# A change to a kernel

A Trainium2 kernel in raw Bass. Each change is traced through the code before it is run; then its result is given, and at the end why.

## The inputs

From the reference program:

~~~python
kernel_name = 'mk_vit_tower_postln_d4_tok_img256_r4_822c09'
~~~

The reference program's inputs, by name, type and shape:

~~~text
x: float32 [16, 3, 96, 96]
L0_tok_W: float32 [64, 768]
L0_tok_b: float32 [64]
L0_attn_ln_w: float32 [64]
L0_attn_ln_b: float32 [64]
L0_attn_Wu: float32 [64, 128]
L0_attn_bu: float32 [128]
L0_attn_Wv: float32 [64, 128]
L0_attn_bv: float32 [128]
L0_attn_Wbase: float32 [64, 128]
L0_attn_bbase: float32 [128]
L0_attn_q_w: float32 [1, 128]
L0_attn_q_b: float32 [1, 128]
L0_attn_k_w: float32 [1, 128]
L0_attn_k_b: float32 [1, 128]
L0_attn_w_rel: float32 [2047]
L0_attn_Wo: float32 [128, 64]
L0_attn_bo: float32 [64]
L0_ffn_gate_w: float32 [64, 8]
L0_ffn_gate_b: float32 [8]
L0_ffn_w1: float32 [8, 64, 256]
L0_ffn_b1: float32 [8, 256]
L0_ffn_w2: float32 [8, 256, 64]
L0_ffn_b2: float32 [8, 64]
L1_attn_nu_log: float32 [64]
L1_attn_theta_log: float32 [64]
L1_attn_gamma_log: float32 [64]
L1_attn_B_re: float32 [64, 64]
L1_attn_B_im: float32 [64, 64]
L1_attn_C_re: float32 [64, 64]
L1_attn_C_im: float32 [64, 64]
L1_ffn_router_w: float32 [8, 64]
L1_ffn_w1: float32 [8, 64, 64]
L1_ffn_b1: float32 [8, 64]
L1_ffn_w2: float32 [8, 64, 64]
L1_ffn_b2: float32 [8, 64]
L2_attn_Wq: float32 [64, 64]
L2_attn_Wk: float32 [64, 64]
L2_attn_Wv: float32 [64, 64]
L2_attn_Wo: float32 [64, 64]
L2_ffn_gamma: float32 [64]
L2_ffn_beta: float32 [64]
L2_ffn_Wr: float32 [64, 8]
L2_ffn_br: float32 [8]
L2_ffn_W1: float32 [8, 64, 128]
L2_ffn_b1: float32 [8, 128]
L2_ffn_W2: float32 [8, 128, 64]
L2_ffn_b2: float32 [8, 64]
L3_attn_W: float32 [64, 64]
L3_ffn_W1: float32 [64, 256]
L3_ffn_b1: float32 [256]
L3_ffn_Wg: float32 [256, 8]
L3_ffn_bg: float32 [8]
L3_ffn_Wd: float32 [8, 256, 64]
L3_ffn_bd: float32 [8, 64]
~~~

## The kernel

This version passes the check below. Parts that the changes do not touch are left out, as marked.

~~~python
from contextlib import ExitStack
import numpy as np
import concourse.bass as bass
from concourse import mybir
ALU = mybir.AluOpType
ACT = mybir.ActivationFunctionType
AX = mybir.AxisListType.X
F32 = mybir.dt.float32
BF16 = mybir.dt.bfloat16
I32 = mybir.dt.int32
P = 128
IMAGES, SIDE, PATCH, CHANNELS = 16, 96, 16, 3
POS = (SIDE // PATCH) ** 2
TOK = IMAGES * POS
D = 64
HALF = TOK // 2
TT, NT = 96, HALF // 96
PER = IMAGES // 2
IN_K = CHANNELS * PATCH * PATCH // P
E = 8
CAP = -(-5 * TOK // (4 * E))
# ... lines 22 to 24 left out
QT = 5
LAST, HALF_KEYS = QT - 1, POS // 2
SCORE_UNITS = [(j, g) for j in (0, 1) for g in range(j + 1)] + [(LAST, s) for s in range(3)] \
    + [(j, g) for j in (2, 3) for g in range(j + 1)]
FT = 5
NEG = -1.0e30
EPS = 1e-5
FMAX = 3.4028234e38
PI = float(np.pi)
WIDTHS = [
    ("tok_w", IN_K * D), ("tok_b_row", P), ("bv_row", P), ("ln_w", 1), ("ln_b", 1),
    ("nu", 1), ("theta", 1), ("gamma_log", 1),
# ... lines 37 to 43 stand in the diff
    ("router_w", 2 * E), ("b1_1", E // 2), ("w1_1", E // 2 * P),
    ("wq2", P), ("wk", P), ("wv2", D),
# ... lines 46 to 53 left out
WCOLS = _at
# ... lines 55 to 68 stand in the diff
    BOFF[_name] = (_at, _at + _w)
# ... lines 70 to 91 stand in the diff
        S = {n: ctx.enter_context(nc.semaphore(n)) for n in SEMS}
        X = sb("patch_sb", [P, IN_K, TOK])
# ... lines 94 to 96 left out
        SL = sb("selectors", [P, SEL1 + SEL2], BF16)
        def w(name, rows=P, r0=0):
            a, b = OFF[name]
            return WT[r0:r0 + rows, a:b]
        def c(name, rows=P, r0=0):
            a, b = COFF[name]
            return CT[r0:r0 + rows, a:b]
        def cb(name, rows=P, r0=0):
            a, b = BOFF[name]
            return BT[r0:r0 + rows, a:b]
        HP = sb("h", [P, HALF])
        XN = sb("xn", [P, HALF])
        XC = sb("centred", [P, HALF])
# ... lines 110 to 112 left out
        RS = sb("rstd", [TT, 4 * NT])
        eps = sb("eps", [P, 2])
        ones = sb("ones", [P, HALF])
        csum = sb("row_sums", [P, 32])
        U, B1, B2 = (sb(n, [P, TOK]) for n in ("u_sb", "base_sb", "base_sw_sb"))
        V = sb("v_sb", [P, 8, P])
        RT = sb("rope_tables", [P, 4, POS])
        QP, QS, KP, KS = (sb(n, [P, TOK]) for n in ("qp", "qs", "kp", "ks"))
        QF, KF = sb("q_rot", [P, TOK]), sb("k_rot", [P, TOK])
        ST, KT = sb("s_biased", [P, 8, POS]), sb("kernel_T", [P, 8, POS])
        UC = sb("u_ctx", [P, TOK])
        lg = sb("logits_sb", [P, 2 * NT, E])
        ex = sb("exp_sb", [P, 2 * NT, E])
        t8 = [sb(f"gate_tmp{i}", [P, 2 * NT, E]) for i in range(4)]
        m6 = [sb(f"gate_col{i}", [P, 2 * NT]) for i in range(6)]
        ohb = sb("onehot_bf", [TT, 2 * NT, E], BF16)
        comb = sb("combine", [P, 2 * NT, E])
        comb3 = sb("combine_parts", [TT, 2 * NT, 4 * E], BF16)
# ... lines 131 to 133 left out
        idle_in = sb("idle_operand", [P, 512], BF16)
# ... lines 135 to 143 stand in the diff
        tt1, tt2 = sb("lru_t1", [P, POS]), sb("lru_t2", [P, POS])
        Cin, Sin, Cout, Sout = (sb(n, [P, POS]) for n in ("rot_in_c", "rot_in_s", "rot_out_c", "rot_out_s"))
        rr = sb("decay", [P, TOK])
# ... lines 147 to 172 left out
        ET = sb("probs3_T", [POS, 8, P])
# ... lines 174 to 180 stand in the diff
        def pieces3(q):
            return ((0, D // 2), (D // 2, D)) if q >= FT - 2 else ((0, D),)
        def y3(q, a, b):
            bank = (4, 0, 1, 2, 3)[q] if a == 0 else {FT - 2: G + 1, FT - 1: MB}[q]
            return PS[0:64 if q == 0 else P, bank, 0:(b - a) * E]
        LT = sb("logits3_T", [P, P + 64])
        R = sb("residual", [P, FT, D])
# ... lines 188 to 190 left out
        PS = ctx.enter_context(nc.psum_tensor("ps", [P, 8, 512], F32))
        ZA, ZB, G, YB, MB = 0, 2, 4, 6, 7
        def two(bank, rows=P, r0=0):
            return PS[r0:r0 + rows, bank:bank + 2, 0:HALF]
        def flat2(bank, n, rows=P):
# ... lines 196 to 198 left out
        psY = PS[:, YB, 0:HALF]
        psVar = PS[0:TT, G, 0:2 * NT]
        psBC = PS[:, G + 1, 0:HALF]
        psBC2 = PS[:, G, 0:HALF]
        psL = PS[0:TT, MB, 0:2 * NT * E].rearrange("p (i e) -> p i e", e=E)
        psN = PS[0:TT, MB, 64:64 + 2 * NT * E].rearrange("p (i e) -> p i e", e=E)
        psCT = PS[0:8 * E, MB, 128:128 + HALF // 2].bitcast(BF16)
        def cols(t):
            return slice(t * TT, (t + 1) * TT)
        psQ = PS[:, ZB:ZB + 2, 0:320].rearrange("p h (j r) -> p h j r", j=QT)
        def slots(x):
            return x[:, :].rearrange("p (j h r) -> p h j r", j=QT, h=2)
        def key_rows(engine, part, h):
            at = 64 + part * IMAGES + h * PER
            engine.dma_start(KB[at:at + PER, :], kp3[:, part, h * NT * D:(h + 1) * NT * D]).then_inc(S["k_bcast"], 16)
# ... lines 214 to 217 left out
        def rows(h):
# ... lines 219 to 229 stand in the diff
            def load(group, sem):
                a, b = OFF[GROUPS[group][0]][0], OFF[GROUPS[group][1]][1]
                sp.dma_start(WT[:, a:b], weights[:, a:b]).then_inc(S[sem], 16)
            load("tok", "tok_w")
            for k in range(IN_K):
                sp.dma_start(X[:, k, :], patches[k]).then_inc(S[f"patch{k}"], 16)
            sp.dma_start(CT[:, :], consts).then_inc(S["const"], 16)
            load("a0", "w_a0")
# ... lines 238 to 243 stand in the diff
            load("r1", "w_r1")
            sp.dma_start(KB[112:120, :], maskk).then_inc(S["maskk"], 16)
            sp.wait_ge(S["zero3"], 3)
            sp.dma_start(BR[0:65:32, :], bias3).then_inc(S["bias3"], 16)
            for g in ("r2", "r3"):
                load(g, "w_" + g)
            for part in range(3):
                sp.wait_ge(S["k_parts"], part + 1)
                key_rows(sp, part, 0)
            for q in range(FT):
                if q < FT - 1:
                    sp.wait_ge(S["out_act"], q + 1)
                else:
                    sp.wait_ge(S["out_dve"], 1)
# ... lines 258 to 261 left out
                else:
                    at = ((q - 1) // 2) * HALF + ((q - 1) % 2) * P
                    sp.dma_start(out[at:at + P, :], O[:, q, :]).then_inc(S["stored"], 16)
            sp.wait_ge(S["stored"], 6 * 16)
        @block.gpsimd
        def _(pool):
            steps = [0]
            def link(ins):
                steps[0] += 1
# ... lines 271 to 277 stand in the diff
                     (REP[:, 1:QT, :, :], NEG), (REP[:, 0, :, 0:8], 3 * NEG), (REP[:, 0, :, 8:SPAD], NEG), (ss[:, :], 1.0)]
# ... lines 279 to 295 left out
            for n, (table, name) in enumerate((("rope_c", "k_w"), ("rope_s", "k_w_sw"), ("rope_c", "k_b"), ("rope_s", "k_b_sw"))):
# ... lines 297 to 303 stand in the diff
            link(pool.tensor_scalar(tt1[:, 0:1], par[:, 6:7], par[:, 6:7], -2.0, ALU.mult, ALU.mult))
            link(pool.tensor_scalar(ck[:, 1:2], tt1[:, 0:1], 1.0, None, ALU.add))
            known = 1
            while known < POS - 1:
# ... lines 308 to 316 left out
                link(pool.tensor_tensor(sk[:, new], sk[:, new], tt2[:, 0:n], ALU.add))
                known += n
            pool.tensor_scalar(Cin[:, :], ck[:, :], par[:, 3:4], None, ALU.mult).then_inc(S["lru_tab"], 1)
# ... lines 320 to 325 stand in the diff
                             cb("id2", 64).unsqueeze(1).to_broadcast([64, POS, D])).then_inc(S["idrep"], 1)
            pool.wait_ge(S["idrep"], 1)
            pool.tensor_copy(QB[64:120, :], cb("selk", 56, 64)).then_inc(S["idrep"], 1)
# ... lines 329 to 331 left out
            for a, b, keys in CUT:
                pool.wait_ge(S["topped"], b * HEADS)
                pool.tensor_tensor(SE[:, a:b, :, 0:keys].rearrange("p j h s -> p (j h) s"),
                                   SC[:, a:b, :, 0:keys].rearrange("p j h s -> p (j h) s"),
                                   top[:, a:b, :, 0].rearrange("p j h -> p (j h)").unsqueeze(2)
                                   .to_broadcast([P, (b - a) * HEADS, keys]), ALU.subtract).then_inc(S["sub2"], 1)
# ... lines 338 to 354 left out
        def _(pe):
            mm = pe.matmul
            def idle(n, bank):
                for _ in range(n):
                    mm(PS[:, bank, :], idle_in[:, 0:P], idle_in[:, :], start=True, stop=True)
# ... lines 360 to 366 left out
            def broadcast(dst, at):
                for t in range(NT):
                    for h in range(2):
                        last = mm(dst[rows(h), cols(t)], RS[:, at + 2 * t + h:at + 2 * t + h + 1].to_broadcast([TT, D]),
# ... lines 371 to 377 stand in the diff
                idle(2, bank)
            def residual(name, stop=False):
                mm(psY, c(name), HP[:, :], start=True, stop=stop, skip_group_check=True)
            def logits(n, src, weight):
                for t in range(NT):
# ... lines 383 to 392 stand in the diff
                        pe.wait_ge(S["act_out"], BASE[n] + ch - 1)
                    for h in range(2):
                        last = mm(PS[:, z + h, 0:HALF], w1[rows(h), ch, :], src[rows(h), :], start=True, stop=True)
                    last.then_inc(S["z_done"], 1)
                def gate(g, bank, after=None):
                    if after is not None:
                        pe.wait_ge(S["gated"], BASE[n] + after + 1)
                    for h in range(2):
                        last = mm(PS[:, bank + h, 0:HALF], sel[:, g, h, :], CT3[:, :], start=True, stop=True)
                    last.then_inc(S["gates"], 1)
                def down(ch):
                    pe.wait_ge(S["gated"], BASE[n] + ch + 1)
                    for h in range(2):
                        last = mm(PS[rows(h), YB, 0:HALF], w2[:, ch, :], HG[:, ch % GRING, h, :],
# ... lines 407 to 463 stand in the diff
                    bias2(False)
                    pe.wait_ge(S["act_out"], BASE[1] + 4)
# ... lines 466 to 469 left out
                else:
# ... lines 471 to 473 left out
                    pe.wait_ge(S["hp"], 6)
                    residual("ident")
                    pe.wait_ge(S["act_out"], BASE[2] + 7)
# ... lines 477 to 479 left out
                    pe.wait_ge(S["act_out"], BASE[2] + 8)
# ... lines 481 to 486 left out
                    down(3)
                    gate(6, ZB, 3)
# ... lines 489 to 494 stand in the diff
            pe.wait_ge(S["tok_w"], 16)
# ... lines 496 to 562 left out
            variance(1)
# ... lines 564 to 577 stand in the diff
            spread(2)
            pe.wait_ge(S["w_r1"], 16)
            pe.wait_ge(S["hp"], 3)
# ... lines 581 to 788 left out
        def _(act):
            steps = [0]
            def link(ins):
                steps[0] += 1
                ins.then_inc(S["act_step"], 1)
                act.wait_ge(S["act_step"], steps[0])
# ... lines 795 to 809 left out
            def hidden(n, func, chunk):
                for ch in chunk:
                    at = BASE[n] + ch
                    act.wait_ge(S["z_done"], at + 1)
                    if at >= RING:
                        act.wait_ge(S["gated"], at - RING + 1)
                    act.activation(HR[:, at % RING, :, :], two(ZA if ch % 2 == 0 else ZB), func,
                                   bias=w(f"b1_{n}")[:, ch:ch + 1]).then_inc(S["act_out"], 1)
# ... lines 818 to 831 left out
            act.activation(halves(B1[:, :]), two(ZA), ACT.Silu, bias=w("bbase")).then_inc(S["silu_base"], 1)
            act.wait_ge(S["proj_base_sw"], 1)
            act.activation(halves(B2[:, :]), two(G), ACT.Silu, bias=w("bbase_sw")).then_inc(S["silu_base"], 1)
# ... lines 835 to 841 left out
            act.wait_ge(S["proj_u"], 1)
# ... lines 843 to 854 stand in the diff
            act.wait_ge(S["w_r1"], 16)
            act.wait_ge(S["exp_in"], 2)
            act.activation(m6[2][0:TT, :], m6[1][0:TT, :], ACT.Tanh, scale=0.5).then_inc(S["exp_out"], 1)
# ... lines 858 to 865 left out
            act.activation(q2b[:, :], qres[0:64, :], ACT.Copy).then_inc(S["q_mid"], 1)
            act.activation(QA[64:128, :], qres[64:128, :], ACT.Copy).then_inc(S["q_low"], 1)
# ... lines 868 to 954 left out
        def _(dve):
            steps = [0]
            def step(ins):
                steps[0] += 1
                ins.then_inc(S["dve_step"], 1)
            def sync():
                dve.wait_ge(S["dve_step"], steps[0])
            def link(ins):
                step(ins)
                sync()
# ... lines 965 to 969 left out
            def variance(k):
                dve.wait_ge(S["sq"], k + 1)
                if k == 4:
                    dve.tensor_copy(in_strips(XC[:, :]), strips(psY)).then_inc(S["xc"], 1)
                else:
                    dve.tensor_copy(XC[:, :], psY).then_inc(S["xc"], 1)
                dve.wait_ge(S["sd"], k + 1 if k < 5 else k + 2)
                n = 4 * NT if k == 5 else 2 * NT
                dve.reciprocal(RS[:, 0:n], SD[0:TT, 0:n]).then_inc(S["rs"], 1)
            def normalise(k, dst, sem, spread=psBC):
                dve.wait_ge(S["bc"], k + 1 if k < 5 else k + 2)
                dve.tensor_tensor(dst, XC[:, :], spread, ALU.mult).then_inc(S[sem], 1)
            def col(x, p, n):
                return x[0:p, 0:n].unsqueeze(2).to_broadcast([p, n, E])
            def t_(x, p, n):
                return x[0:p, 0:n, :]
            def top_first(dst, score, best, tmp, mxi, p, n):
                link(dve.tensor_tensor(t_(tmp, p, n), t_(score, p, n), col(best, p, n), ALU.is_equal))
# ... lines 988 to 1002 stand in the diff
            def top2(n):
                p, k = TT, 2 * NT
                best, kept, first = t8[2], t8[3], t8[1]
# ... lines 1006 to 1008 left out
                dve.tensor_tensor(m6[1][0:p, :], best[0:p, :, 1], best[0:p, :, 0], ALU.subtract).then_inc(S["exp_in"], 1)
# ... lines 1010 to 1034 left out
                dve.tensor_tensor(comb3[:, :, E:4 * E].rearrange("p i (a e) -> p i a e", a=3),
                                  t_(best, p, k).unsqueeze(2).to_broadcast([p, k, 3, E]),
                                  tparts[:, :, :].rearrange("p a i -> p i a").unsqueeze(3).to_broadcast([p, k, 3, E]),
# ... lines 1038 to 1050 stand in the diff
            dve.memset(SL[:, :], 0.0).then_inc(S["rows_zero"], 1)
            dve.memset(CT3[:, :], 0.0).then_inc(S["rows_zero"], 1)
            dve.memset(CTF[:, :], 0.0).then_inc(S["rows_zero"], 1)
            dve.memset(comb3[:, :, 3 * E:4 * E], 0.0).then_inc(S["rows_zero"], 1)
# ... lines 1055 to 1065 left out
            dve.wait_ge(S["hp"], 1)
# ... lines 1067 to 1106 left out
            dve.scalar_tensor_tensor(cen, csum[:, 0:cen_n].unsqueeze(2).to_broadcast([P, cen_n, D]), -1.0 / D, cen,
                                     ALU.mult, ALU.add).then_inc(S["cen_c"], 1)
            def router(n, scaled):
                p, k = TT, 2 * NT
                dve.wait_ge(S["logits"], n + 1)
                if scaled is not None:
                    dve.wait_ge(S["rs"], scaled + 1)
# ... lines 1114 to 1117 left out
                if n == 2:
                    link(dve.tensor_tensor(lg[0:p, :, :], psL, RS[:, 2 * NT:4 * NT].unsqueeze(2).to_broadcast([p, k, E]),
                                           ALU.mult))
                    link(dve.tensor_tensor(lg[0:p, :, :], lg[0:p, :, :],
                                           BRC[:, :].unsqueeze(1).to_broadcast([p, k, E]), ALU.add))
            def in_order(x):
# ... lines 1124 to 1156 stand in the diff
            def by_image(ap):
# ... lines 1158 to 1183 left out
            dve.tensor_tensor(strips(HP[:, :]), in_strips(XC[:, :]), in_strips(psBC), ALU.mult).then_inc(S["hp"], 1)
# ... lines 1185 to 1327 left out
def _constants():
    cst = np.zeros((P, CCOLS), np.float32)
    bcs = np.zeros((P, BCOLS), np.float32)
    def put(dst, off, name, a, r0=0):
        s, e = off[name]
        dst[r0:r0 + a.shape[0], s:e] = a.reshape(a.shape[0], -1)
# ... lines 1334 to 1340 left out
    ang = (freq[:, None] * np.arange(POS)[None, :])
    put(cst, COFF, "rope_c", np.concatenate([np.cos(ang), np.cos(ang)]))
# ... lines 1343 to 1351 stand in the diff
    hit = (np.arange(IMAGES)[:, None] == image) & real
    diag = np.arange(8)[:, None] == own
# ... lines 1354 to 1356 left out
    put(bcs, BOFF, "selk", np.tile(hit, (3, 1)).astype(np.float32), 64)
# ... lines 1358 to 1366 left out
    sels = np.concatenate([sel1.reshape(8 * E, -1), sel2.reshape(8 * E, -1)], 1)
    bf = mybir.dt.np(BF16)
    return cst, bcs.astype(bf), sels.astype(bf), np.ascontiguousarray(mask).astype(bf)
def _pack(i):
    pk = np.zeros((P, WCOLS), np.float32)
    def put(name, a, r0=0):
        s, e = OFF[name]
        pk[r0:r0 + a.shape[0], s:e] = a.reshape(a.shape[0], -1)
    def col(name, a):
        put(name, a.reshape(-1, 1))
    def both(name, a):
        put(name, a)
        put(name, a, 64)
# ... lines 1380 to 1384 left out
    def over(name, a):
        put(name, np.tile(a.reshape(1, -1), (P, 1)))
# ... lines 1387 to 1389 left out
    put("tok_b_row", np.tile(i["L0_tok_b"], 2).reshape(1, -1))
# ... lines 1391 to 1406 left out
    at = np.arange(POS)
    both("bias_rel", i["L0_attn_w_rel"][MPE - 1 + at[:, None] - at[None, :]])
    put("Wo", i["L0_attn_Wo"])
    put("bo_row", np.tile(i["L0_attn_bo"], 2).reshape(1, -1))
    def parts(name, b2):
# ... lines 1412 to 1420 stand in the diff
    put("lru_c2", np.concatenate([ci, cr]))
    put("w2_1", i["L1_ffn_w2"].reshape(E // 2, P, D).transpose(1, 0, 2))
# ... lines 1423 to 1443 left out
    both("w1_3", i["L3_ffn_W1"])
    put("Wg", i["L3_ffn_Wg"].reshape(2, P, E).transpose(1, 0, 2))
# ... lines 1446 to 1451 stand in the diff
    i = {k: np.asarray(v) for k, v in inputs.items()}
    side = SIDE // PATCH
    x = i["x"].reshape(IMAGES, CHANNELS, side, PATCH, side, PATCH).transpose(1, 3, 5, 0, 2, 4)
    cst, bcs, sels, mask = _constants()
    arrays = {
        "patches": np.ascontiguousarray(x.reshape(IN_K, P, TOK)),
        "weights": _pack(i),
        "consts": cst,
# ... lines 1460 to 1465 stand in the diff
    args = [nc.dram_tensor(n, a.shape, mybir.dt.from_np(a.dtype), kind="ExternalInput").ap()
            for n, a in arrays.items()]
    scratch = nc.dram_tensor("k_scratch", (3, TOK, D), BF16, kind="Internal").ap()
# ... lines 1469 to 1472 left out
~~~

## The check

Each version is built for the chip and then run in the instruction-level simulator with its race detector on. The run must end, and the outputs must be finite and agree with the reference within bounds. A version can fail by a data race, a semaphore race, a deadlock, NaN or inf, wrong values, a read of memory that it has not written, or a refusal by the build. The simulator fills memory that was never written with NaN and refuses most reads of bytes that still belong to an earlier tile.

## Change 1, to the kernel above

~~~diff
--- before.py
+++ after.py
@@ -37,7 +37,7 @@
     ("bu", 1), ("bbase", 1), ("bbase_sw", 1),
     ("q_w", 1), ("q_b", 1), ("q_w_sw", 1), ("q_b_sw", 1), ("k_w", 1), ("k_b", 1), ("k_w_sw", 1), ("k_b_sw", 1),
     ("Wu", P), ("Wbase", P), ("Wbase_sw", P), ("Wv", P), ("bias_rel", POS), ("Wo", D), ("bo_row", P),
-    ("gate_w", 2 * E), ("gb0", E), ("b1_0", 2 * E), ("b2_0", P), ("w1_0", 2 * E * P),
+    ("gate_w", 2 * E), ("gb0", E), ("w1_0", E * P),
     ("w2_0", 2 * E * D),
     ("lru_c1", D), ("lru_c2", D), ("w2_1", E // 2 * D), ("b2_1", P), ("wo2", P), ("w2_2", E * D), ("b2_2", P),
     ("lru_b1", P), ("lru_b2", P),
@@ -55,14 +55,14 @@
 GROUPS = {"tok": ("tok_w", "gamma_log"), "a0": ("bu", "bo_row"), "f0": ("gate_w", "w1_0"), "f0b": ("w2_0", "w2_0"),
           "cen": ("lru_c1", "b2_2"), "r1": ("lru_b1", "w1_1"), "r2": ("wq2", "w1_2"), "r3": ("W3", "Wd")}
 CONST_WIDTHS = [("ident", P), ("ident2", P), ("centre", P), ("mean", 2), ("rope_c", POS), ("rope_s", POS), ("sign", 1),
-                ("first", E)]
+                ("first", E), ("slot_id", E)]
 COFF = {}
 _at = 0
 for _name, _w in CONST_WIDTHS:
     COFF[_name] = (_at, _at + _w)
     _at += _w
 CCOLS = _at
-BCONST_WIDTHS = [("ones_tri", 2 * TT), ("ident", P), ("id2", D), ("selk", (QT + 1) * P)]
+BCONST_WIDTHS = [("ones_tri", 2 * TT), ("ident", P), ("id2", D), ("selk", (QT + 1) * P), ("slot_base", 2 * NT * E)]
 BOFF = {}
 _at = 0
 for _name, _w in BCONST_WIDTHS:
@@ -70,22 +70,28 @@
     _at += _w
 BCOLS = _at
 SEL1, SEL2 = 2 * E * P, E * P
+SLOT_STEP = 1024
+SAT = 3.3895313892515355e38
+SQ_SCALE = 2.0 ** -80
+SQ_SAT = (SAT * SQ_SCALE) ** 2 * (1 - 1e-6)
 SEMS = """tok_w const bconst sels maskk patch0 patch1 patch2 patch3 patch4 patch5
 w_a0 w_f0 w_f0b w_cen w_r1 w_r2 w_r3
 zero3 rows_c wo_c cen_c wr_gam wr_bet_mm wr_bet rows_zero still topped replaced filled idrep
+iota0 rows0 x0_t x0_ready slot slot_b slot_in disp_dve disp_pool xd_done xd_dve xd_act z0 h0_dve h0_act ys_done ys_in
+put_dve put_pool gate0 gate0_b gate0_in back over
 acc sq xc var sd rs bc hp xn
 dve_step act_step pool_step
 lru_exp lru_ang lru_sin lru_tab
 proj_base proj_base_sw proj_v proj_u silu_base silu_v silu_u rope_tab rope_in q_ready k_ready qk_done kern_ready ctx_done uc_ready
 logits exp_in exp_out onehot counted comb_split comb_turned comb_t ctf_ready gates z_done act_out gated y_done
-guard_read guarded
+guarded
 lru_u lru_w
 k_done q_done v2_done q_hi q_rest q_mid q_low q_parts k_parts k_bcast v2_ready score_mm score_red late_keys late_keys_in top_in top_out top_sum sub2 exp2_out norm2
 prob2 prob2_t prob2_copied ctx2_done ctx2_ready
 x3_done x3_ready s3_done h3_t h3_copied exp3_in exp3_out p3_ready p3_t p3_copied0 p3_copied1
 h3_ready y3_done comb3_done wd_c logits3_T logits3_in bias3 bias3_c bias3_split hres hres_in tile3 ss
 out_act out_dve stored""".split()
-def tower(nc, patches, weights, consts, bconsts, sels, maskk, bias3, scratch, out):
+def tower(nc, patches, weights, consts, bconsts, sels, maskk, iota, rows0, bias3, scratch, out):
     with ExitStack() as ctx:
         def sb(name, shape, dt=F32):
             return ctx.enter_context(nc.sbuf_tensor(name, shape, dt))
@@ -135,9 +141,23 @@
         RING, GRING = 8, 4
         HR = sb("hidden", [P, RING, 2, HALF])
         HG = sb("hidden_gated", [P, GRING, 2, HALF])
-        RY = sb("guard_y", [P, HALF])
+        DT = HR[0:CAP, :, :, :]
+        IN_X, SLOTS = 4, E * CAP
+        x_flat, g_flat = X[:, :, :].rearrange("p k t -> p (k t)"), HG[:, :, :, :].rearrange("p g h n -> p (g h n)")
+        DS = [x_flat[0:TT, i * SLOTS:(i + 1) * SLOTS] for i in range(IN_X)] \
+            + [g_flat[0:TT, i * SLOTS:(i + 1) * SLOTS] for i in range(2 * NT - IN_X)]
+        IO = sb("slot_iota", [TT, SLOTS])
+        BR0 = sb("bias0_rows", [33, E * D])
+        XK = sb("x0_tok", [TT, 2 * NT, D])
+        slot = sb("slot_of_token", [TT, 2 * NT])
+        SLB = KP[:, :].rearrange("p (h n) -> p h n", h=2)
+        XD = sb("x0_slots", [P, SLOTS // 2])
+        HD = [[x[:, 0:4 * CAP] for x in pair] for pair in ((U, B1), (B2, UC))]
+        YP, YN = (x[0:CAP, 0:E * D].rearrange("p (s g f) -> p s g f", s=2, g=2) for x in (KS, QP))
+        YS = QF[0:CAP, 0:E * D].rearrange("p (e d) -> p e d", d=D)
+        PB, RQ = QS[:, 0:HALF], QS[:, HALF:TOK]
+        RY, RX = sb("guard_y", [P, HALF]), sb("limits_y", [P, HALF])
         nf = sb("nonfinite", [P, HALF], I32)
-        np_, nm = sb("plus_inf", [P, HALF]), sb("minus_inf", [P, HALF])
         par = sb("lru_par", [P, 8])
         kint = sb("lru_turns", [P, 1], I32)
         ck, sk = sb("lru_cos", [P, POS]), sb("lru_sin_sb", [P, POS])
@@ -174,7 +194,7 @@
         HB = sb("h_by_image", [POS, PER, P])
         HH = HR[:, 0:2, :, :].rearrange("p c h n -> p c (h n)")
         BR = sb("bias3_rows", [65, E * D])
-        BT3, BR3 = sb("bias3_bf", [65, E * D], BF16), sb("bias3_rest", [65, E * D])
+        BT3, BR3 = sb("bias3_bf", [65, E * D], BF16), KF[0:65, 0:E * D]
         BD3 = sb("bias3_parts", [65, E * D], BF16)
         one3 = sb("ones_bf", [65, P], BF16)
         YM = X[:, :, :].rearrange("p k t -> p (k t)")[:, 0:FT * (E + 1) * D].rearrange("p (i d e) -> p i d e", e=E + 1, d=D)
@@ -219,11 +239,24 @@
             return slice(h * 64, h * 64 + 64)
         def img(b):
             return (b % 2) * 64, b // 2
-        FFN = {0: (2 * E, lambda ch: ch // 2), 1: (E // 2, lambda ch: ch), 2: (E, lambda ch: ch)}
-        BASE = {0: 0, 1: 2 * E, 2: 2 * E + E // 2}
-        GBASE = {0: 0, 1: E, 2: E + E // 2}
-        CHUNKS = 2 * E + E // 2 + E
-        GATE_AT = {0: [G] * (2 * E - 4) + [ZA] * 2 + [ZB] * 2, 1: [G, ZA, ZB, G], 2: [G, ZA, G, ZB, ZA, G, ZB, ZA]}
+        FFN = {1: E // 2, 2: E}
+        BASE = {1: 0, 2: E // 2}
+        CHUNKS = E // 2 + E
+        GATE_AT = {1: [G, ZA, ZB, G], 2: [G, ZA, G, ZB, ZA, G, ZB, ZA]}
+        PUT_DVE, PUT_POOL = [0, 1, 4, 3, 6], [5, 2, 7]
+        POOL_TILE = 2 * NT - 1
+        def putter(e):
+            return ("put_dve", PUT_DVE.index(e) + 1) if e in PUT_DVE else ("put_pool", PUT_POOL.index(e) + 1)
+        def staged(x):
+            return x.rearrange("p (g s f) -> p s g f", g=2, s=2)
+        psD = PS[:, G, 0:SLOTS // 2]
+        psS = PS[0:CAP, MB, 0:E * D]
+        psBack = PS[:, G, 0:HALF]
+        def token_ids():
+            return SLB[0:CAP, :, :].rearrange("p h n -> p (h n)")
+        def put_rows(engine, e):
+            return engine.tensor_scalar(DT[:, e, :, :].rearrange("p h n -> p (h n)"), token_ids(),
+                                        c("slot_id", CAP)[:, e:e + 1], None, ALU.is_equal)
         block = ctx.enter_context(nc.Block())
         @block.sync
         def _(sp):
@@ -238,6 +271,9 @@
             load("cen", "w_cen")
             load("f0", "w_f0")
             sp.dma_start(BT[:, :], bconsts).then_inc(S["bconst"], 16)
+            sp.dma_start(IO[:, :], iota).then_inc(S["iota0"], 16)
+            sp.dma_start(BR0[0:4, :], rows0[0:4, :]).then_inc(S["rows0"], 16)
+            sp.dma_start(BR0[32:33, :], rows0[4:5, :]).then_inc(S["rows0"], 16)
             sp.wait_ge(S["rows_zero"], 4)
             sp.dma_start(SL[0:8 * E, :], sels).then_inc(S["sels"], 16)
             load("f0b", "w_f0b")
@@ -271,7 +307,7 @@
                 ins.then_inc(S["pool_step"], 1)
                 pool.wait_ge(S["pool_step"], steps[0])
             def gates32(n):
-                pool.wait_ge(S["comb_t"], n + 1)
+                pool.wait_ge(S["comb_t"], n)
                 pool.tensor_copy(CTF[0:8 * E, :], CT3[0:8 * E, :]).then_inc(S["ctf_ready"], 1)
             fills = [(eps[:, 0:1], EPS), (eps[:, 1:2], EPS * EPS), (ones[:, :], 1.0), (SC[:, :, :, :], NEG), (PR[:, :, :, :], 0.0), (VB[:, :, :, :], 0.0),
                      (warm[:, :], 0.0), (rr[:, :], 1.0),
@@ -297,7 +333,6 @@
                 pool.tensor_scalar(RT[:, n, :], c(table), w(name), None, ALU.mult).then_inc(S["rope_tab"], 1)
             pool.wait_ge(S["rope_tab"], 4)
             pool.tensor_tensor(RT[:, 2, :], RT[:, 2, :], RT[:, 3, :], ALU.add).then_inc(S["rope_tab"], 1)
-            gates32(0)
             pool.wait_ge(S["lru_sin"], 2)
             link(pool.tensor_scalar(rr[:, :], rr[:, :], par[:, 1:2], None, ALU.mult))
             link(pool.tensor_copy(sk[:, 1:2], par[:, 5:6]))
@@ -320,6 +355,13 @@
             pool.tensor_scalar(Sin[:, :], sk[:, :], par[:, 3:4], c("sign"), ALU.mult, ALU.mult).then_inc(S["lru_tab"], 1)
             pool.tensor_scalar(Cout[:, :], ck[:, :], c("sign"), None, ALU.mult).then_inc(S["lru_tab"], 1)
             pool.tensor_scalar(Sout[:, :], sk[:, :], -1.0, None, ALU.mult).then_inc(S["lru_tab"], 1)
+            pool.wait_ge(S["iota0"], 16)
+            pool.wait_ge(S["slot"], 1)
+            pool.tensor_scalar(DS[POOL_TILE], IO[:, :], slot[:, POOL_TILE:POOL_TILE + 1], None, ALU.is_equal)\
+                .then_inc(S["disp_pool"], 1)
+            pool.wait_ge(S["slot_in"], 1)
+            for e in PUT_POOL:
+                put_rows(pool, e).then_inc(S["put_pool"], 1)
             gates32(1)
             pool.wait_ge(S["bconst"], 16)
             pool.tensor_copy(KB[0:64, :].rearrange("p (s e) -> p s e", s=POS),
@@ -371,7 +413,7 @@
                                   c("ident", TT)[:, 0:TT], start=True, stop=True)
                 last.then_inc(S["bc"], 1)
             def spread(k):
-                bank = MB if k == 4 else ZA
+                bank = {1: YB, 4: MB}.get(k, ZA)
                 idle(0 if k in (1, 3, 4) else 3, bank)
                 pe.wait_ge(S["rs"], k + 1)
                 broadcast(psBC, 0)
@@ -383,10 +425,10 @@
                     last = mm(PS[0:TT, MB, 2 * E * t:2 * E * (t + 1)], src[:, cols(t)], weight, start=True, stop=True)
                 last.then_inc(S["logits"], 1)
             def ffn(n, src):
-                chunks, gate_of = FFN[n]
+                chunks = FFN[n]
                 w1 = w(f"w1_{n}").rearrange("p (c f) -> p c f", f=P)
                 w2 = w(f"w2_{n}").rearrange("p (c d) -> p c d", d=D)
-                sel = (SL[:, 0:SEL1] if n != 1 else SL[:, SEL1:SEL1 + SEL2]).rearrange("p (g h f) -> p g h f", h=2, f=P)
+                sel = (SL[:, 0:SEL1] if n == 2 else SL[:, SEL1:SEL1 + SEL2]).rearrange("p (g h f) -> p g h f", h=2, f=P)
                 def up(ch):
                     z = ZA if ch % 2 == 0 else ZB
                     if ch >= 2:
@@ -407,57 +449,23 @@
                                   start=False, stop=(ch == chunks - 1), skip_group_check=True)
                     last.then_inc(S["y_done"], 1)
                 def bias2(start):
-                    pe.wait_ge(S["ctf_ready"], n + 1)
+                    pe.wait_ge(S["ctf_ready"], n)
                     mm(psY, w(f"b2_{n}"), CTF[:, :], start=start, stop=False, skip_group_check=True)
-                early = {0: (2, 4), 1: (4, 4), 2: (5, 5)}[n]
-                for ch in range(early[0]):
+                early = {1: 4, 2: 5}[n]
+                for ch in range(early):
                     up(ch)
-                if n == 0:
-                    pe.wait_ge(S["onehot"], 1)
-                    pe.wait_ge(S["bconst"], 16)
-                    tri = cb("ones_tri", TT).rearrange("p (a t) -> p a t", a=2)
-                    mm(psN, tri[:, 1, :], ohb[:, :, :], start=True, stop=False, skip_group_check=True)
-                    for k in range(2 * NT - 1):
-                        later = 2 * NT - 1 - k
-                        last = mm(psN[:, k + 1:2 * NT, :], tri[:, 0, :],
-                                  ohb[:, k, :].unsqueeze(1).to_broadcast([TT, later, E]),
-                                  start=False, stop=(later == 1), skip_group_check=True)
-                    last.then_inc(S["counted"], 1)
-                for ch in range(early[0], early[1]):
-                    up(ch)
-                pe.wait_ge(S["comb_split"], n + 1)
+                pe.wait_ge(S["comb_split"], n)
                 for t in range(NT):
                     last = pe.transpose(psCT[:, cols(t)], comb3[:, 2 * t:2 * t + 2, :].rearrange("p i e -> p (i e)"),
                                         cb("ident", TT)[:, 0:TT])
                 last.then_inc(S["comb_turned"], 1)
                 if n == 1:
                     residual("ident2")
-                if n == 0:
-                    up(4)
                 if n == 2:
                     up(5)
-                pe.wait_ge(S["comb_t"], n + 1)
+                pe.wait_ge(S["comb_t"], n)
                 pe.wait_ge(S["sels"], 16)
-                if n == 0:
-                    gate(0, G)
-                    up(5)
-                    bias2(True)
-                    up(6)
-                    up(7)
-                    for pair in range(1, E - 2):
-                        gate(pair, G, 2 * pair - 1)
-                        down(2 * pair - 2)
-                        down(2 * pair - 1)
-                        for ch in (2 * pair + 6, 2 * pair + 7):
-                            if ch < chunks:
-                                up(ch)
-                    pe.wait_ge(S["act_out"], chunks - 1)
-                    gate(E - 2, ZA)
-                    pe.wait_ge(S["act_out"], chunks)
-                    gate(E - 1, ZB)
-                    for ch in range(chunks - 6, chunks):
-                        down(ch)
-                elif n == 1:
+                if n == 1:
                     gate(0, G)
                     pe.wait_ge(S["act_out"], BASE[1] + 3)
                     gate(1, ZA)
@@ -489,6 +497,99 @@
                     gate(7, ZA, 4)
                     for ch in range(4, chunks):
                         down(ch)
+            def experts0():
+                w1 = w("w1_0").rearrange("p (e c f) -> p e c f", c=2, f=P)
+                w2 = w("w2_0").rearrange("p (e c d) -> p e c d", c=2, d=D)
+                slots = SLOTS // 2
+                def before_up(s):
+                    for g in range(2):
+                        mm(PS[:, 2 * s + g, 0:4 * CAP].rearrange("p (j n) -> p j n", j=4),
+                           BR0[0:4, (2 * s + g) * P:(2 * s + g + 1) * P],
+                           c("ident")[0:4, 0:4].unsqueeze(2).to_broadcast([4, 4, CAP]),
+                           start=True, stop=False, skip_group_check=True)
+                def dispatch(i):
+                    if i == POOL_TILE:
+                        pe.wait_ge(S["disp_pool"], 1)
+                    else:
+                        pe.wait_ge(S["disp_dve"], i + 1)
+                    for g in range(2):
+                        last = mm(psD[rows(g), :], XK[:, i, :], DS[i][:, g * slots:(g + 1) * slots],
+                                  start=(i == 0), stop=(i == 2 * NT - 1), skip_group_check=True)
+                    return last
+                def up(s):
+                    pe.wait_ge(S["xd_dve" if s == 0 else "xd_act"], 1)
+                    for r in range(2):
+                        for ch in range(2):
+                            for g in range(2):
+                                j = 2 * r + ch
+                                last = mm(PS[:, 2 * s + g, j * CAP:(j + 1) * CAP], w1[rows(g), 2 * s + r, ch, :],
+                                          XD[rows(g), (2 * s + r) * CAP:(2 * s + r + 1) * CAP],
+                                          start=False, stop=True, skip_group_check=True)
+                    last.then_inc(S["z0"], 1)
+                def down(s):
+                    for g in range(2):
+                        pe.wait_ge(S["h0_act" if g == 0 else "h0_dve"], s + 1)
+                        for r in range(2):
+                            e = 4 * g + 2 * s + r
+                            for ch in range(2):
+                                last = mm(psS[:, e * D:(e + 1) * D], HD[s][g][:, (2 * r + ch) * CAP:(2 * r + ch + 1) * CAP], w2[:, e, ch, :],
+                                          start=False, stop=(ch == 1), skip_group_check=True)
+                    last.then_inc(S["ys_done"], 1)
+                def bring_back(s):
+                    pe.wait_ge(S["ys_in"], s + 1)
+                    for g in range(2):
+                        for r in range(2):
+                            e = 4 * g + 2 * s + r
+                            sem, count = putter(e)
+                            pe.wait_ge(S[sem], count)
+                            for h in range(2):
+                                last = mm(psBack[rows(h), :], YS[:, e, :], DT[:, e, h, :],
+                                          start=(s == g == r == 0), stop=(s == g == r == 1), skip_group_check=True)
+                    return last
+                pe.wait_ge(S["bconst"], 16)
+                tri = cb("ones_tri", TT).rearrange("p (a t) -> p a t", a=2)
+                mm(psN, tri[0:1, 0, :], cb("slot_base", 1).rearrange("p (i e) -> p i e", e=E),
+                   start=True, stop=False, skip_group_check=True)
+                idle(4, YB)
+                pe.wait_ge(S["onehot"], 1)
+                mm(psN, tri[:, 1, :], ohb[:, :, :], start=False, stop=False, skip_group_check=True)
+                for k in range(2 * NT - 1):
+                    later = 2 * NT - 1 - k
+                    last = mm(psN[:, k + 1:2 * NT, :], tri[:, 0, :],
+                              ohb[:, k, :].unsqueeze(1).to_broadcast([TT, later, E]),
+                              start=False, stop=(later == 1), skip_group_check=True)
+                last.then_inc(S["counted"], 1)
+                pe.wait_ge(S["rows0"], 32)
+                pe.wait_ge(S["x0_ready"], 2 * NT)
+                before_up(0)
+                pe.wait_ge(S["slot"], 1)
+                for h in range(2):
+                    for t in range(NT):
+                        i = h * NT + t
+                        last = mm(PS[:, ZB + h, cols(t)], slot[:, i:i + 1].to_broadcast([TT, P]), c("ident", TT)[:, 0:TT],
+                                  start=True, stop=True)
+                last.then_inc(S["slot_b"], 1)
+                for i in range(3):
+                    dispatch(i)
+                mm(psS, ones[32:33, 0:CAP], BR0[32:33, :], start=True, stop=False, skip_group_check=True)
+                dispatch(3)
+                dispatch(4)
+                pe.wait_ge(S["slot_in"], 1)
+                before_up(1)
+                dispatch(5).then_inc(S["xd_done"], 1)
+                up(0)
+                up(1)
+                pe.wait_ge(S["gate0"], 1)
+                for t in range(NT):
+                    for h in range(2):
+                        last = mm(psBC[rows(h), cols(t)], m6[3][0:TT, 2 * t + h:2 * t + h + 1].to_broadcast([TT, D]),
+                                  c("ident", TT)[:, 0:TT], start=True, stop=True)
+                last.then_inc(S["gate0_b"], 1)
+                pe.wait_ge(S["w_f0b"], 16)
+                down(0)
+                down(1)
+                bring_back(0)
+                bring_back(1).then_inc(S["back"], 1)
             pe.wait_ge(S["still"], 1)
             idle(6, ZA)
             pe.wait_ge(S["filled"], 3)
@@ -564,14 +665,13 @@
             pe.wait_ge(S["xc"], 2)
             pe.wait_ge(S["w_f0"], 16)
             logits(0, XC, w("gate_w"))
+            for t in range(NT):
+                last = pe.transpose(PS[0:TT, ZA, t * P:(t + 1) * P], XC[:, cols(t)], c("ident"))
+            last.then_inc(S["x0_t"], 1)
             spread(1)
-            pe.wait_ge(S["w_f0b"], 16)
-            pe.wait_ge(S["hp"], 2)
-            ffn(0, HP)
+            experts0()
+            residual("ident")
             idle(2, ZA)
-            pe.wait_ge(S["guard_read"], 1)
-            residual("ident")
-            idle(4, ZA)
             pe.wait_ge(S["guarded"], 1)
             mm(psY, c("centre"), RY[:, :], start=False, stop=True, skip_group_check=True).then_inc(S["acc"], 1)
             variance(2)
@@ -843,12 +943,29 @@
             act.activation(halves(U[:, :]), two(YB), ACT.Silu, bias=w("bu")).then_inc(S["silu_u"], 1)
             table(ACT.Sqrt)
             square(1, "acc", 2)
+            act.wait_ge(S["x0_t"], 1)
+            act.wait_ge(S["rs"], 2)
+            for t in range(NT):
+                for h in range(2):
+                    act.activation(XK[:, h * NT + t, :], PS[0:TT, ZA, t * P + h * D:t * P + (h + 1) * D], ACT.Copy,
+                                   scale=RS[:, 2 * t + h:2 * t + h + 1]).then_inc(S["x0_ready"], 1)
             table(ACT.Exp)
             act.wait_ge(S["exp_in"], 1)
             act.activation(ex[0:TT, :, :], t8[0][0:TT, :, :], ACT.Exp).then_inc(S["exp_out"], 1)
-            act.wait_ge(S["w_f0"], 16)
-            hidden(0, ACT.Relu, range(2 * E))
+            act.wait_ge(S["slot_b"], 1)
+            act.activation(SLB[:, :, :], two(ZB), ACT.Copy).then_inc(S["slot_in"], 1)
             table(ACT.Sqrt)
+            act.wait_ge(S["xd_done"], 1)
+            act.activation(XD[:, 2 * CAP:4 * CAP], psD[:, 2 * CAP:4 * CAP], ACT.Copy).then_inc(S["xd_act"], 1)
+            for s in range(2):
+                act.wait_ge(S["z0"], s + 1)
+                act.activation(HD[s][0], PS[:, 2 * s, 0:4 * CAP], ACT.Relu)\
+                   .then_inc(S["h0_act"], 1)
+            act.wait_ge(S["gate0_b"], 1)
+            act.activation(PB[:, :], psBC, ACT.Copy).then_inc(S["gate0_in"], 1)
+            act.wait_ge(S["back"], 1)
+            act.activation(RQ, psBack, ACT.Square, scale=SQ_SCALE).then_inc(S["over"], 1)
+            act.activation(RX[:, :], psBack, ACT.Copy, scale=1.0e4 / SAT).then_inc(S["over"], 1)
             square(2, "acc", 3)
             square(3, "acc", 4)
             table(ACT.Gelu)
@@ -988,15 +1105,10 @@
                 link(dve.tensor_tensor(t_(tmp, p, n), t_(tmp, p, n),
                                        c("first", p).unsqueeze(1).to_broadcast([p, n, E]), ALU.mult))
                 link(dve.tensor_reduce(mxi[0:p, 0:n], t_(tmp, p, n), AX, ALU.max))
-                link(dve.tensor_tensor(t_(dst, p, n), t_(tmp, p, n), col(mxi, p, n), ALU.is_equal))
-            def split_gates(n):
-                link(dve.tensor_copy(comb3[:, :, 0:E], comb[0:TT, :, :]))
-                link(dve.tensor_tensor(t8[1][0:TT, :, :], comb[0:TT, :, :], comb3[:, :, 0:E], ALU.subtract))
-                link(dve.tensor_copy(comb3[:, :, E:2 * E], t8[1][0:TT, :, :]))
-                dve.tensor_tensor(comb3[:, :, 2 * E:3 * E], t8[1][0:TT, :, :], comb3[:, :, E:2 * E],
-                                  ALU.subtract).then_inc(S["comb_split"], 1)
+                if dst is not None:
+                    link(dve.tensor_tensor(t_(dst, p, n), t_(tmp, p, n), col(mxi, p, n), ALU.is_equal))
             def turned_gates(n):
-                dve.wait_ge(S["comb_turned"], n + 1)
+                dve.wait_ge(S["comb_turned"], n)
                 dve.tensor_copy(CT3[0:8 * E, :], psCT).then_inc(S["comb_t"], 1)
                 if n == 2:
                     normalise(5, HP[:, :], "hp", psY)
@@ -1038,13 +1150,12 @@
                                   ALU.mult).then_inc(S["comb_split"], 1)
                 turned_gates(n)
             def gate_hidden(n):
-                chunks, gate_of = FFN[n]
-                for ch in range(chunks):
+                for ch in range(FFN[n]):
                     at = BASE[n] + ch
                     dve.wait_ge(S["act_out"], at + 1)
                     if at >= GRING:
                         dve.wait_ge(S["y_done"], at - GRING + 1)
-                    dve.wait_ge(S["gates"], GBASE[n] + gate_of(ch) + 1)
+                    dve.wait_ge(S["gates"], at + 1)
                     dve.tensor_tensor(HG[:, at % GRING, :, :], HR[:, at % RING, :, :], two(GATE_AT[n][ch]), ALU.mult)\
                        .then_inc(S["gated"], 1)
             dve.memset(idle_in[:, :], 0.0).then_inc(S["still"], 1)
@@ -1124,33 +1235,62 @@
                 return x.rearrange("p (h t) e -> p h t e", h=2)
             def by_tile(x):
                 return x.rearrange("p (t h) e -> p h t e", h=2)
+            def experts0():
+                k = 2 * NT
+                count = t8[1][0:TT, :, :]
+                dve.wait_ge(S["counted"], 1)
+                link(dve.tensor_tensor(count, psN, ohb[:, :, :], ALU.mult))
+                dve.tensor_reduce(slot[:, :], count, AX, ALU.add).then_inc(S["slot"], 1)
+                dve.wait_ge(S["slot"], 1)
+                dve.wait_ge(S["iota0"], 16)
+                for i in range(POOL_TILE):
+                    dve.tensor_scalar(DS[i], IO[:, :], slot[:, i:i + 1], None, ALU.is_equal).then_inc(S["disp_dve"], 1)
+                dve.wait_ge(S["exp_out"], 1)
+                link(dve.tensor_reduce(m6[2][0:TT, :], ex[0:TT, :, :], AX, ALU.add))
+                dve.reciprocal(m6[3][0:TT, :], m6[2][0:TT, :]).then_inc(S["gate0"], 1)
+                dve.wait_ge(S["slot_in"], 1)
+                def put(n):
+                    put_rows(dve, PUT_DVE[n]).then_inc(S["put_dve"], 1)
+                def relu(s):
+                    dve.wait_ge(S["z0"], s + 1)
+                    dve.tensor_scalar(HD[s][1], PS[:, 2 * s + 1, 0:4 * CAP], 0.0, None,
+                                      ALU.max).then_inc(S["h0_dve"], 1)
+                def finite(s):
+                    dve.wait_ge(S["ys_done"], s + 1)
+                    step(dve.tensor_scalar(YP[:, s, :, :], staged(psS)[:, s], 0.0, SAT, ALU.max, ALU.min))
+                    step(dve.tensor_scalar(YN[:, s, :, :], staged(psS)[:, s], 0.0, -SAT, ALU.min, ALU.max))
+                    sync()
+                    dve.tensor_tensor(staged(YS[:, :, :].rearrange("p e d -> p (e d)"))[:, s], YP[:, s, :, :], YN[:, s, :, :],
+                                      ALU.add).then_inc(S["ys_in"], 1)
+                put(0)
+                dve.wait_ge(S["xd_done"], 1)
+                dve.tensor_copy(XD[:, 0:2 * CAP], psD[:, 0:2 * CAP]).then_inc(S["xd_dve"], 1)
+                put(1)
+                put(2)
+                relu(0)
+                put(3)
+                relu(1)
+                put(4)
+                finite(0)
+                finite(1)
+                dve.wait_ge(S["gate0_in"], 1)
+                dve.wait_ge(S["back"], 1)
+                step(dve.tensor_tensor(RY[:, :], psBack, PB[:, :], ALU.mult))
+                dve.wait_ge(S["over"], 1)
+                step(dve.tensor_scalar(nf[:, :], RQ, SQ_SAT, None, ALU.is_ge))
+                dve.wait_ge(S["over"], 2)
+                sync()
+                dve.copy_predicated(RY[:, :], nf[:, :], RX[:, :]).then_inc(S["guarded"], 1)
             variance(1)
             router(0, 1)
             link(dve.tensor_reduce(m6[0][0:TT, :], lg[0:TT, :, :], AX, ALU.max))
+            top_first(None, lg, m6[0], t8[1], m6[1], TT, 2 * NT)
+            dve.tensor_tensor(in_order(ohb[:, :, :]), by_tile(t8[1][0:TT, :, :]), by_tile(col(m6[1], TT, 2 * NT)), ALU.is_equal)\
+               .then_inc(S["onehot"], 1)
             dve.tensor_tensor(t8[0][0:TT, :, :], lg[0:TT, :, :], col(m6[0], TT, 2 * NT), ALU.subtract)\
                .then_inc(S["exp_in"], 1)
             normalise(1, HP[:, :], "hp")
-            top_first(t8[2], lg, m6[0], t8[1], m6[1], TT, 2 * NT)
-            dve.tensor_copy(in_order(ohb[:, :, :]), by_tile(t8[2][0:TT, :, :])).then_inc(S["onehot"], 1)
-            dve.wait_ge(S["exp_out"], 1)
-            link(dve.tensor_reduce(m6[2][0:TT, :], ex[0:TT, :, :], AX, ALU.add))
-            link(dve.reciprocal(m6[3][0:TT, :], m6[2][0:TT, :]))
-            link(dve.tensor_tensor(comb[0:TT, :, :], t8[2][0:TT, :, :], col(m6[3], TT, 2 * NT), ALU.mult))
-            dve.wait_ge(S["counted"], 1)
-            link(dve.tensor_scalar(by_tile(t8[1][0:TT, :, :]), in_order(psN), CAP + 0.5, None, ALU.is_lt))
-            link(dve.tensor_tensor(comb[0:TT, :, :], comb[0:TT, :, :], t8[1][0:TT, :, :], ALU.mult))
-            split_gates(0)
-            turned_gates(0)
-            gate_hidden(0)
-            dve.wait_ge(S["y_done"], 2 * E)
-            dve.tensor_copy(RY[:, :], psY).then_inc(S["guard_read"], 1)
-            dve.wait_ge(S["guard_read"], 1)
-            step(dve.tensor_scalar(np_[:, :], RY[:, :], FMAX, 1.0e4, ALU.is_gt, ALU.mult))
-            step(dve.tensor_scalar(nm[:, :], RY[:, :], -FMAX, 1.0e4, ALU.is_lt, ALU.mult))
-            step(dve.tensor_scalar(nf[:, :], RY[:, :], 0.0, 0.0, ALU.mult, ALU.not_equal))
-            sync()
-            link(dve.tensor_tensor(np_[:, :], np_[:, :], nm[:, :], ALU.subtract))
-            dve.copy_predicated(RY[:, :], nf[:, :], np_[:, :]).then_inc(S["guarded"], 1)
+            experts0()
             variance(2)
             normalise(2, HP[:, :], "hp")
             dve.wait_ge(S["lru_tab"], 4)
@@ -1343,9 +1483,11 @@
     put(cst, COFF, "rope_s", np.concatenate([-np.sin(ang), np.sin(ang)]))
     put(cst, COFF, "sign", np.concatenate([np.ones((64, 1)), -np.ones((64, 1))]))
     put(cst, COFF, "first", np.tile(E - np.arange(E), (P, 1)))
+    put(cst, COFF, "slot_id", SLOT_STEP * np.arange(E)[None, :] + np.arange(P)[:, None] + 1)
     put(bcs, BOFF, "ones_tri", np.stack([np.ones((TT, TT)), np.triu(np.ones((TT, TT)))], 1))
     put(bcs, BOFF, "ident", eye)
     put(bcs, BOFF, "id2", np.concatenate([eye64, eye64]))
+    put(bcs, BOFF, "slot_base", np.tile(SLOT_STEP * np.arange(E), 2 * NT).reshape(1, -1))
     slot = np.arange(QT * P)
     image, own = (slot % P) // 64 * PER + slot % 8, slot % 64 // 8
     real = slot // P * 8 + own < POS
@@ -1412,9 +1554,9 @@
         diag(name, np.tile(b2, (4, 1)))
     diag("gate_w", i["L0_ffn_gate_w"])
     over("gb0", i["L0_ffn_gate_b"])
-    put("b1_0", i["L0_ffn_b1"].reshape(2 * E, P).T)
-    parts("b2_0", i["L0_ffn_b2"])
-    both("w1_0", i["L0_ffn_w1"].transpose(1, 0, 2).reshape(D, 2 * E * P))
+    w10 = i["L0_ffn_w1"].transpose(1, 0, 2).reshape(D, 2, E * P)
+    put("w1_0", w10[:, 0])
+    put("w1_0", w10[:, 1], 64)
     put("w2_0", i["L0_ffn_w2"].reshape(2 * E, P, D).transpose(1, 0, 2))
     cr, ci = i["L1_attn_C_re"].T, i["L1_attn_C_im"].T
     put("lru_c1", np.concatenate([cr, ci]))
@@ -1446,6 +1588,9 @@
     over("bg", i["L3_ffn_bg"])
     put("Wd", i["L3_ffn_Wd"].reshape(E, 2, P, D).transpose(2, 1, 3, 0))
     return pk
+def _rows0(b1, b2):
+    by_bank = b1.reshape(2, 2, 2, 2, P).transpose(2, 3, 1, 0, 4)
+    return np.concatenate([by_bank.reshape(4, 4 * P), b2.reshape(1, E * D)], 0).astype(np.float32)
 def kernel(**inputs):
     import concourse.bacc as bacc
     from concourse.bass_utils import run_bass_kernel_spmd as run
@@ -1460,6 +1605,9 @@
         "bconsts": bcs,
         "sels": sels,
         "maskk": mask,
+        "iota": np.tile((SLOT_STEP * np.arange(E)[:, None] + np.arange(CAP)[None, :] + 1).reshape(1, -1), (TT, 1))
+        .astype(np.float32),
+        "rows0": _rows0(i["L0_ffn_b1"], i["L0_ffn_b2"]),
         "bias3": np.tile(i["L3_ffn_bd"].T.reshape(1, -1), (3, 1)).astype(np.float32),
     }
     nc = bacc.Bacc("TRN2", target_bir_lowering=False, num_devices=1)
~~~

### Trace

1. Diff in order.
- WIDTHS: `b1_0` and `b2_0` go, `w1_0` is halved to E*P. `slot_id` and `slot_base` are added.
- SEMS: handshakes for the layer 0 experts are added, `guard_read` goes.
- SBUF: DT over HR; DS over X and HG; new IO, BR0, XK, slot, XD, RX. SLB, HD, YP, YN, YS, PB, RQ and BR3 alias KP, U/B1/B2/UC, KS, QP, QF, QS and KF.
- FFN, BASE and GATE_AT lose layer 0. psD and psBack lie in bank G=4, psS in MB=7.
- sync: three loads. Pool: DS[5], three put_rows, `gates32(0)` removed.
- PE: `ffn(0)` becomes `experts0`; transposes of XC go to bank 0; spread(1) idles in YB.
- ACT: XK, SLB, half of XD, relu, PB, RQ, RX. DVE: the rest. Host: packing and two inputs.

2. Sizes. TOK=576, HALF=288, NT=3, CAP=90, SLOTS=720. Four DS tiles need 2880 of X's 3456 columns; two need 1440 of HG's 2304. DT[e] is 576 wide. HD uses 360 of 576 columns. Each psS row is 512 fp32, one whole bank, and psD is 360. All fit.

3. Space per partition. Added: IO 2880, BR0 2048, XK 1536, slot 24, XD 1440, RX 1152, constants 32+96, total 9208 B. Removed: w1_0 4096, b1_0 64, b2_0 512, np_/nm 2304, BR3 2048, total 9024 B. Net is +184 B. The whole total cannot be formed from the printed lines.

4. Do slot numbers meet the iota? psN holds 1024*e + rank. `slot_base` tops out at 7168 = 7*1024, exact in bf16. IO holds 1024*e+1..+90, so rank 91 to 576 matches nothing, which is the old CAP+0.5 test. `slot_id` has the same +1 base. `ohb`, `slot` and `XK[:, h * NT + t]` all use (h, t) order. Values agree.

5. Expert index. up(s) takes `w1[rows(g), 2 * s + r, ch]`, and `w10` puts experts 4g.. on half g, so e = 4g+2s+r. BR0's rows are j=2r+ch and its columns (2s+g)*P, as `by_bank` gives. down and bring_back use the same e. Consistent.

6. Semaphore cycles. DVE makes `slot` after `counted`. PE then issues `slot_b`, ACT `slot_in`, Pool DS[5] needs only `slot`, and dispatch(5) gives `xd_done`. DVE waits for `exp_out` first, and ACT's exp precedes its `slot_b` wait. up(0) needs `xd_dve`, up(1) `xd_act`, both after `xd_done`. `gate0` is raised before any put. PUT_DVE has five puts, all before finite(0), and bring_back's waits are at most 5 and 3. `gates32(n)` with count n matches `turned_gates(n)`. No cycle.

7. Removed wait `hp >= 2`: is HP written before `residual("ident")`? normalise(1) precedes `experts0` on DVE, and PE later waits for `slot` and `ys_in` from later DVE instructions. VectorE's queue is strict FIFO, so HP is settled well before.

8. Bank 0: x0 transposes are read by ACT, and `before_up(0)` comes after `x0_ready >= 2*NT`, so the overwrite is ordered. Banks 2 and 3: `before_up(1)` follows `slot_in`. Bank 4 is reused by bring_back after `xd_dve` and `xd_act` were both met in up. Bank 5: gate broadcast after `gate0`, later than normalise(1)'s read.

9. Bank 7 at the start. It holds psL (columns 0:48) and psN (64:112). The old psN matmuls sat behind `pe.wait_ge(S["onehot"], 1)`, after DVE had read psL. Now `mm(psN, tri[0:1, 0, :], cb("slot_base", 1)...)` comes before that wait. What precedes it on PE? spread(1) waits `rs >= 2`, then broadcasts; then only `bconst`. On DVE `rs` is raised in variance(1), and router(0, 1) follows it with waits on `logits` and `rs`. The line that turns logits into lg is in the left-out part, but it follows those waits, and psL is where the logits lie. So the DVE read of bank 7 and the PE write to bank 7, quadrants 0 to 2, are unordered. The bytes differ; the bank does not.

10. Does that matter? The Trainium skill's PSUM page says a TensorE write against a VectorE read of one bank and quadrant collides even on disjoint columns, and asks for guards by bank × quadrant.

11. Same question for psS. down(0) raises `ys_done` to 1. DVE's finite(0) then reads `staged(psS)[:, 0]`, bank 7, partitions 0:90. PE goes straight on to down(1), whose waits `h0_act >= 2` and `h0_dve >= 2` are already met, because DVE ran relu(1) before finite(0). It writes `psS[:, e * D:(e + 1) * D]` for s=1 in bank 7. Nothing makes down(1) wait for finite(0)'s reads; PE's next wait on them is `ys_in`, in bring_back, after down(1). The columns are disjoint, the bank and quadrants shared, and overlap is the natural schedule.

12. Bank 4 reads. After `xd_done`, ACT copies `psD[:, 2 * CAP:4 * CAP]` and DVE `psD[:, 0:2 * CAP]` with no order between them. After `back`, ACT squares psBack while DVE multiplies it. These read/read pairs also share bank and quadrants. By contrast variance() holds DVE on `sq` before it reads psY, and `y3` places its second piece in another bank, so the remaining code keeps engines apart by bank.

13. Guard. RY's product, nf and RX are covered by `sync()` and `over >= 2` before `copy_predicated`. SQ_SAT is about 8e28, finite. The clamp of psS to ±SAT stops inf before bring_back. BR3 over KF depends on left-out users of the bias split, so its order cannot be decided here.

14. HR and HG reuse by layer 1: ACT writes HR after `over`, hence after `back`, when PE has read DT; DVE writes HG after `guarded`. Ordered.

15. Weighing. Values, indices, space and handshakes trace clean. The exposed places are the unguarded shares of bank 7 (psN prefill against psL; down(1) against finite(0)) and of bank 4 (ACT with DVE). The prefill is met first. The forecast is a PSUM bank conflict; the doubt is whether the detector counts disjoint columns of one bank, for by bytes every access is ordered.

Verdict before the run: it fails with a data race (chance of passing: 42 in 100).

### Result

The version failed with a data race.

~~~text
PsumBankConflict: PSUM bank conflict (core 0): DVE READ(ps) and the earlier PE WRITE(ps) both use PSUM bank 7, partitions 0-31, and nothing orders them: the earlier instruction is PE instruction #147 and engine DVE is only synchronized with PE instructions through #135.
Prior Instruction I-440 :  PE Matmult wait:S[bconst]>=16 out=[dt.float32@ps_set+3648:[[4096, 96], [1, 48]]] in=[dt.bfloat16@bconsts_sb_set+1152:[[1200, 1], [1, 48]], dt.bfloat16@bconsts_sb_set:[[1200, 1], [1, 96]]] start_tensor_calc=True stop_tensor_calc=False tile_size=(32, 128) tile_position=(0, 0) 
Current Instruction I-1387 : DVE TensorTensor wait:S[rs]>=2 out=[dt.float32@logits_sb_set:[[48, 96], [1, 48]]] in=[dt.float32@ps_set+3584:[[4096, 96], [1, 48]], dt.float32@rstd_set:[[12, 96], [1, 6], [0, 8]]] op=AluOpType.mult  update:S[dve_step]++1
~~~

## Trying a fix

Step 9 found it: PE #147 is the `slot_base` prefill of psN, I-1387 router 0's read of psL, both bank 7, with DVE synchronized only through #135. The prefill must follow `onehot`. Steps 11 and 12 name the same slip in banks 7 and 4, mended too.

~~~diff
--- before.py
+++ after.py
@@ -549,8 +549,8 @@
                 pe.wait_ge(S["bconst"], 16)
                 tri = cb("ones_tri", TT).rearrange("p (a t) -> p a t", a=2)
+                idle(4, YB)
+                pe.wait_ge(S["onehot"], 1)
                 mm(psN, tri[0:1, 0, :], cb("slot_base", 1).rearrange("p (i e) -> p i e", e=E),
                    start=True, stop=False, skip_group_check=True)
-                idle(4, YB)
-                pe.wait_ge(S["onehot"], 1)
                 mm(psN, tri[:, 1, :], ohb[:, :, :], start=False, stop=False, skip_group_check=True)
                 for k in range(2 * NT - 1):
@@ -956,5 +956,5 @@
             act.activation(SLB[:, :, :], two(ZB), ACT.Copy).then_inc(S["slot_in"], 1)
             table(ACT.Sqrt)
-            act.wait_ge(S["xd_done"], 1)
+            act.wait_ge(S["xd_dve"], 1)
             act.activation(XD[:, 2 * CAP:4 * CAP], psD[:, 2 * CAP:4 * CAP], ACT.Copy).then_inc(S["xd_act"], 1)
             for s in range(2):
@@ -1257,5 +1257,5 @@
                                       ALU.max).then_inc(S["h0_dve"], 1)
                 def finite(s):
-                    dve.wait_ge(S["ys_done"], s + 1)
+                    dve.wait_ge(S["ys_done"], 2)
                     step(dve.tensor_scalar(YP[:, s, :, :], staged(psS)[:, s], 0.0, SAT, ALU.max, ALU.min))
                     step(dve.tensor_scalar(YN[:, s, :, :], staged(psS)[:, s], 0.0, -SAT, ALU.min, ALU.max))
@@ -1276,8 +1276,8 @@
                 dve.wait_ge(S["gate0_in"], 1)
                 dve.wait_ge(S["back"], 1)
-                step(dve.tensor_tensor(RY[:, :], psBack, PB[:, :], ALU.mult))
                 dve.wait_ge(S["over"], 1)
                 step(dve.tensor_scalar(nf[:, :], RQ, SQ_SAT, None, ALU.is_ge))
                 dve.wait_ge(S["over"], 2)
+                step(dve.tensor_tensor(RY[:, :], psBack, PB[:, :], ALU.mult))
                 sync()
                 dve.copy_predicated(RY[:, :], nf[:, :], RX[:, :]).then_inc(S["guarded"], 1)
~~~

`onehot` follows the psL read on DVE, so the prefill is ordered. `finite` waits for both `down` calls, whose relus precede it; ACT copies psD after DVE; DVE reads psBack after both ACT reads. No wait closes a cycle: `xd_dve` needs only `put(0)` and `xd_done`, and `over` needs only `back`. No space or count changes. The remaining risk is a later fault, chiefly BR3 over KF, whose users are left out. Chance of passing: 77 in 100.

The patched version passed the check.

The conflict is gone, and the check passes with all four hunks together; none was run alone or on a chip. The patch cures the fault, giving up the prefill ahead of `onehot` and the bank 4 and 7 overlaps. "must follow `onehot`" is too strong: any signal after the psL read would do. "No space or count changes" is false: `finite(0)` now waits for 2.

## Why change 1 failed

The Trainium skill's PSUM page gives the rule: two engines may not use one bank and quadrant unordered, even on different columns. In the starting kernel all `psN` matmuls stood behind the `onehot` wait, which ends a linked chain from `lg`. A chip would be exposed too: the page measures such pairs as `PSUM_COLLISION`, with mostly wrong data for the reader, when they overlap in time.

The trace in hindsight. Step 9 decided it, with step 10 supplying the rule. Step 9 inferred the `psL` read from a left-out line; the message prints that read.

Step 15's "by bytes every access is ordered" says too much: the two sets of 48 columns share no byte, so by bytes they need no order, but they have none, and step 13 had left the accesses to `KF` undecided. Its doubt about disjoint columns is settled: the checker counts them. Step 11's reason, that DVE ran `relu(1)` first, covers `h0_dve` only; `h0_act` is raised by ACT, so that wait need not be met already, though it does not order `down(1)` behind the reads of `finite(0)` either. Step 6 says too much twice, without harm: Pool's `DS[5]` also waits for `iota0`, and `gate0` comes before DVE's puts only, since Pool's puts wait for `slot_in` and not for `gate0`.

The pairs of steps 11 and 12 were never reported, since the first conflict ended the run and the patched version orders them. Whether the checker counts two reads therefore stays open; on a chip, by the PSUM page, they collide when they overlap. Step 13's question about `KF` cannot be answered from the printed lines, but the patched version keeps that alias and passes.

To carry over. When an instruction that uses PSUM is hoisted above a wait, check which accesses of other engines to its bank and quadrants that wait also kept apart from it, including those to other columns through another view.
